# A change to a kernel

A Trainium2 kernel in raw Bass. Each change is traced through the code before it is run; then its result is given, and at the end why.

## The inputs

From the reference program:

~~~python
kernel_name = 'mk_gnn_resnorm_d4_gnn_r16_a645b5'
~~~

The reference program's inputs, by name, type and shape:

~~~text
x: float32 [3125, 64]
src: int32 [100000]
dst: int32 [100000]
edge_attr_4: float32 [100000, 4]
edge_type_9: int32 [100000]
node_vec: float32 [3125]
L0_gnn_Wq: float32 [64, 64]
L0_gnn_bq: float32 [64]
L0_gnn_Wk: float32 [64, 64]
L0_gnn_bk: float32 [64]
L0_gnn_Wv: float32 [64, 64]
L0_gnn_bv: float32 [64]
L0_gnn_Wo: float32 [64, 64]
L0_gnn_bo: float32 [64]
L0_gnn_Wf: float32 [64, 64]
L0_gnn_bf: float32 [64]
L0_gnn_gamma: float32 [64]
L0_gnn_beta: float32 [64]
L1_gnn_W: float32 [64, 64]
L1_gnn_We: float32 [3, 64]
L1_gnn_be: float32 [64]
L1_gnn_Wpre: float32 [192, 64]
L1_gnn_bpre: float32 [64]
L1_gnn_Wpost: float32 [832, 64]
L1_gnn_bpost: float32 [64]
L1_gnn_Wih: float32 [64, 192]
L1_gnn_bih: float32 [192]
L1_gnn_Whh: float32 [64, 192]
L1_gnn_bhh: float32 [192]
L2_gnn_W1a: float32 [64, 128]
L2_gnn_b1a: float32 [128]
L2_gnn_W1b: float32 [128, 128]
L2_gnn_b1b: float32 [128]
L2_gnn_W2a: float32 [128, 128]
L2_gnn_b2a: float32 [128]
L2_gnn_W2b: float32 [128, 128]
L2_gnn_b2b: float32 [128]
L2_gnn_Wlin: float32 [128, 64]
L2_gnn_blin: float32 [64]
L3_gnn_weights: float32 [3, 18, 64, 64]
L3_gnn_biases: float32 [3, 18, 64]
~~~

## The kernel

This version passes the check below. Parts that the changes do not touch are left out, as marked.

~~~python
from contextlib import ExitStack, nullcontext
import concourse.bass as bass
from concourse import mybir
F32 = mybir.dt.float32
BF16 = mybir.dt.bfloat16
I32 = mybir.dt.int32
I16 = mybir.dt.int16
U8 = mybir.dt.uint8
ALU = mybir.AluOpType
ACT = mybir.ActivationFunctionType
X_AXIS = mybir.AxisListType.X
P = 128
N, E, C, R = 3125, 100000, 64, 9
NB = 25
NP = NB * P
NV = N // NB
HEADS, HD = 4, 16
SLOTS = 16
SUB = 4
REC = 6
EP, EW = 80, 1250
ROW = 125
NROW = E // ROW
NSTAGE = 2
STEPS = 6400
SP_ = STEPS // P
HT, HI = 16, 25
GT = 9
GW = GT * P
KEY = 4096.0
BIG = 1.0e30
EPS = 1e-5
KV = 2 * C + 2
GROUPS = [list(range(g, min(g + 4, NB))) for g in range(0, NB, 4)]
PAIRS = [list(range(g, min(g + 2, NB))) for g in range(0, NB, 2)]
def build(nc, a, out):
    dram = lambda name, shape, dt=F32: nc.dram_tensor(name, shape, dt, kind="Internal").ap()
# ... lines 38 to 42 left out
    step_tab = dram("step_tab", [STEPS], I16)
# ... lines 44 to 50 left out
    with ExitStack() as ctx:
        sb = lambda name, shape, dt=F32: ctx.enter_context(nc.sbuf_tensor(name, shape, dt))
        sem = lambda name: ctx.enter_context(nc.semaphore(name))
        arena = sb("arena", [P, 26600])
        def at(off, parts, *shape, dt=F32):
            n = 1
            for s in shape:
                n *= s
            v = arena[0:parts, off:off + n]
            if dt != F32:
                v = v.bitcast(dt)
            if len(shape) == 2:
                v = v.rearrange("p (a b) -> p a b", b=shape[1])
            if len(shape) == 3:
                v = v.rearrange("p (a b c) -> p a b c", b=shape[1], c=shape[2])
            return v
# ... lines 67 to 78 left out
        G = [at(0, P, SLOTS, KV), at(2080, P, SLOTS, KV)]
        G1 = [at(0, P, SLOTS, C), at(2080, P, SLOTS, C)]
        G3 = [at(0, P, SLOTS, 2 * C), at(2080, P, SLOTS, 2 * C)]
        prod = at(4160, P, SLOTS, 2 * C)
        weighted = at(6208, P, SLOTS, C + HEADS)
        ownR = at(7296, P, NB, 3 * C)
        accV = at(12100, P, NB, C + HEADS)
        onehot = at(13800, P, 4 * GW, dt=BF16).rearrange("p (r s c) -> p r s c", r=2, s=4)
        colI = at(18408, P, GW // 2, dt=I16)
        atS = at(23450, P, NP // 2, dt=BF16)
        packed = at(25050, P, GW, dt=I32)
# ... lines 90 to 113 left out
        T1 = sb("T1", [P, NP])
        T2 = sb("T2", [P, NP])
        xN = sb("xN", [P, NB, C])
        x1R = sb("x1R", [P, NB, C])
        stepW = sb("step_word", [1, STEPS + 1], I16)
        stage = T2[:, 0:NSTAGE * 8 * C].rearrange("p (s b c) -> p s b c", s=NSTAGE, b=2)
        accT = sb("accT", [P, NB, R])
        histo = sb("histo", [P, NB * R])
        rec = [sb(f"rec{u}", [P, SLOTS, REC], I32) for u in range(2)]
        win = [sb(f"win{u}", [P, 1], I32) for u in range(2)]
        digit = sb("digit", [P, SLOTS])
        codes = sb("codes", [P, NB, 2])
        identB = sb("identB", [P, P], BF16)
        masks = [sb(f"mask{u}", [P, SLOTS])[:] for u in range(2)]
# ... lines 128 to 136 left out
        red = sb("red", [P, 2 * C + 4])
# ... lines 138 to 144 left out
        zerosb = sb("zerosb", [P, GW // 3], BF16)
        ident = sb("ident", [P, P])
# ... lines 147 to 149 left out
        slotF = sb("slotF", [P, SLOTS])
# ... lines 151 to 168 left out
        totI = sb("totI", [P, 3], I32)
# ... lines 170 to 194 left out
        tp = ctx.enter_context(nc.psum_tensor("tp", [P, 2, 512], F32))
        mm = ctx.enter_context(nc.psum_tensor("mm", [P, 2, 512], F32))
        l3 = ctx.enter_context(nc.psum_tensor("l3", [P, 3, 512], F32))
        hist = ctx.enter_context(nc.psum_tensor("hist", [P, 512], F32))
# ... lines 199 to 210 left out
        steps_done, steps_out, steps_in = sem("steps_done"), sem("steps_out"), sem("steps_in")
# ... lines 212 to 229 left out
        codes_done, codes_out = sem("codes_done"), sem("codes_out")
        col_ready = sem("col_ready")
        oh_ready, oh_summed = sem("oh_ready"), sem("oh_summed")
        a_copied, a_bytes = sem("a_copied"), sem("a_bytes")
        at_full, at_ready, at_out = sem("at_full"), sem("at_ready"), sem("at_out")
        at_in = [sem(f"at_in{k}") for k in range(5)]
        parts_ready, conv_full, conv_evac = sem("parts_ready"), sem("conv_full"), sem("conv_evac")
# ... lines 237 to 243 left out
            def __init__(self, name):
                self.win_ready = sem(name + "_win_ready")
                self.rec_landed = [sem(f"{name}_rec_landed{u}") for u in range(2)]
                self.rows_landed = [sem(f"{name}_rows_landed{u}") for u in range(2)]
                self.rec_used = sem(name + "_rec_used")
                self.free = sem(name + "_free")
        LOOP0, LOOP1, LOOP2, LOOP3 = (Gather(f"loop{n}") for n in range(4))
        block = ctx.enter_context(nc.Block())
        NCONST = 11
        NW = 42
        RANK_DVE = 12
        TP_H1 = 8 * len(GROUPS)
        MM_MLP = [2 * len(GROUPS) + 1 + len(GROUPS) + 3 * len(PAIRS), 5 * len(GROUPS) + 1 + len(GROUPS) - len(GROUPS) + 3 * len(PAIRS)]
        tmin_small = at(26575, EP, 10)
        hsrc_q = at(20250, ROW, NROW, dt=I32)
        WMAX = 64 * (NB - 1) + 32 + SLOTS
        block_of = lambda word: nc.s_assert_within(word >> 6, 0, NB - 1)
        finished = lambda word: nc.s_assert_within(word >> 6, 1, NB - 1)
        at_banks = [tp[:, 0], tp[:, 1], mm[:, 0], mm[:, 1]]
        conv_banks = [l3[:, 0], l3[:, 1], l3[:, 2], hist[:], mm[:, 1]]
        a_blk = T2[:, 0:3 * GW // 2].bitcast(BF16).rearrange("p (k c) -> p k c", k=3)
        K_, CNT_, START_, END_, DEG_, KEYN_, NKEY_, RANK_, RA_, RB_, DEGR_, PTR_, REM_, MAXD_, NIT_, ZP_, SAFE_, HAS_, RATIO_, MU_, VAR_, STD_, LOGD_, CNTT_ = range(24)
        S = lambda k: small[:, k, :]
        SI = lambda k: smallI[:, k, :]
        def bc(ap2, n):
            return ap2.unsqueeze(2).to_broadcast([ap2.shape[0], ap2.shape[1], n])
        def bm(ap2, n):
            return ap2.unsqueeze(1).to_broadcast([ap2.shape[0], n, ap2.shape[1]])
        @block.sync
        def _(sp):
            dma = sp.dma_start
            row = lambda v: v.rearrange("(a n) -> a n", a=1)
            dma(dst_sb, a["dst"].rearrange("(p n) -> p n", p=EP)).then_inc(edges_in, 16)
            dma(src_sb, a["src"].rearrange("(p n) -> p n", p=EP)).then_inc(edges_in, 16)
            dma(typ_sb, a["edge_type_9"].rearrange("(p n) -> p n", p=EP)).then_inc(edges_in, 16)
            dma(attr_sb, a["edge_attr_4"].rearrange("(p n) c -> p n c", p=EP)).then_inc(edges_in, 16)
            sp.wait_ge(pads_clear, 1)
            dma(xN[0:NV], a["x"].rearrange("(p b) c -> p b c", b=NB)).then_inc(x_in, 16)
            dma(nv[0:NV], a["node_vec"].rearrange("(p b) -> p b", b=NB)).then_inc(x_in, 16)
            sp.wait_ge(tmin_cast, 1)
            dma(tmin_tab.rearrange("(p n) -> p n", p=EP), tmin_small).then_inc(tmin_out, 16)
            sp.wait_ge(tmin_out, 16)
            dma(tminB, row(tmin_tab).to_broadcast([P, NROW])).then_inc(tmin_in, 16)
# ... lines 287 to 292 left out
            for k, pair in enumerate(PAIRS):
                s, b = k % NSTAGE, slice(pair[0], pair[-1] + 1)
                sp.wait_ge(stage_ready, k + 1)
                dma(kv_rows[:, b, 0:2 * C], stage[:, s, 0:len(pair), 0:2 * C]).then_inc(stage_out[s], 16)
                dma(own_rows[:, b, 0:2 * C], stage[:, s, 0:len(pair), 2 * C:]).then_inc(stage_out[s], 16)
            sp.wait_ge(start_done, 1)
            dma(start_tab[0:NP].rearrange("(p b) -> p b", b=NB), S(START_)).then_inc(start_out, 16)
            dma(start_tab[NP:].rearrange("(a n) -> a n", a=1), totF[0:1, 1:2]).then_inc(start_out, 16)
            sp.wait_ge(start_out, 32)
            dma(S(END_), start_tab[1:].rearrange("(p b) -> p b", b=NB)).then_inc(end_in, 16)
            sp.wait_ge(key_done, 1)
            dma(key_tab.rearrange("(p b) -> p b", b=NB), S(KEYN_)).then_inc(key_out, 16)
            sp.wait_ge(key_out, 16)
            dma(keyB, row(key_tab).to_broadcast([P, NP])).then_inc(key_in, 16)
            sp.wait_ge(codes_done, 1)
            dma(kv_rows[:, :, 2 * C:], codes[:]).then_inc(codes_out, 16)
            sp.wait_ge(info_out, 16 * NB)
            dma(infoR[:], info_tab.rearrange("(p b) c -> p b c", b=NB)).then_inc(info_in, 16)
            sp.wait_ge(steps_done, 1)
            dma(step_tab.rearrange("(p n) -> p n", p=P), tabI[:]).then_inc(steps_out, 16)
            sp.wait_ge(steps_out, 16)
            dma(stepW[:, 1:], row(step_tab)).then_inc(steps_in, 16)
            dma(hsrc, a["src"].rearrange("(p n) -> p n", p=ROW)).then_inc(hist_in, 16)
            dma(htyp, a["edge_type_9"].rearrange("(p n) -> p n", p=ROW)).then_inc(hist_in, 16)
            for b in range(NB):
                sp.wait_ge(at_ready, b + 2)
                dma(at_tab[b], atS).then_inc(at_out, 16)
            sp.wait_ge(hist_done, 1)
            dma(cnt_tab.rearrange("(p b) c -> p b c", b=NB),
# ... lines 322 to 325 left out
            with sp.If(big < 1):
                for s in range(2 * NB):
                    if s >= 5:
                        sp.wait_ge(conv_full, s - 4)
                    dma(atL[s % 5], at_tab[s % NB]).then_inc(at_in[s % 5], 16)
        @block.gpsimd
        def _(pool):
# ... lines 333 to 354 left out
            def gather(dst, table, index):
                return pool.indirect_dma_start(dst, None, table, offs(ap=index, axis=0))
            def scatter(table, index, src, **kw):
                return pool.indirect_dma_start(table, offs(ap=index, axis=0), src, None, **kw)
# ... lines 359 to 370 left out
            for b in range(NB):
                gather(ownR[:, b], own_tab, infoR[:, b, 0:1]).then_inc(own_in, 16)
            def gather_loop(L, buf, table):
                pairs = pool.value_load(totI[0:1, 0:1], min_val=HI + 1, max_val=STEPS // 2 - 1)
                pool.wait_ge(L.win_ready, 1)
                gather(rec[0][:].rearrange("p s c -> p (s c)"), rec_tab, win[0][:]).then_inc(L.rec_landed[0], 16)
                with pool.Fori(0, pairs) as i:
                    for u in range(2):
                        word = pool.value_load(stepW[0:1, bass.ds(2 * i + u + 1, 1)], min_val=0, max_val=WMAX)
                        left = word & 31
                        pool.wait_ge(L.rec_landed[u], 16 * (i + 1))
                        pool.wait_ge(L.free, 2 * i + u + 1)
                        pool.sem_inc(pool_steps, 1)
                        for s in range(SLOTS // SUB):
                            if s == 2:
                                pool.wait_ge(L.win_ready, 2 * i + u + 2)
                                pool.wait_ge(L.rec_used, 2 * i + u + 1)
                                pool.sem_inc(pool_steps, 1)
                                gather(rec[1 - u][:].rearrange("p s c -> p (s c)"), rec_tab,
                                       win[1 - u][:]).then_inc(L.rec_landed[1 - u], 16)
                            with (pool.If(left >= s * SUB + 1) if s else nullcontext()):
                                for j in range(s * SUB, s * SUB + SUB):
                                    gather(buf[u][:, j], table, rec[u][:, j, 0:1]).then_inc(
                                        L.rows_landed[u], 16)
                pool.wait_ge(L.rec_landed[0], 16 * (pairs + 1))
                pool.sem_inc(pool_steps, 1)
            pool.wait_ge(steps_in, 16)
            pool.iota(colI, pattern=[[1, GW]], base=0, channel_multiplier=0,
                      allow_small_or_imprecise_dtypes=True).then_inc(col_ready, 1)
            pool.wait_ge(w_spread, 1)
            pool.affine_select(out=Wslots[:], in_=Wslots[:], compare_op=ALU.is_ge, fill=0.0, base=0,
# ... lines 402 to 434 left out
        def _(pe):
            ring = {"tp": 0, "mm": 0}
            def transpose_group(aps):
                k = ring["tp"]
                if k >= 2:
                    pe.wait_ge(tp_evac, k - 1)
                for j, ap in enumerate(aps):
                    last = pe.transpose(tp[0:ap.shape[1], k % 2, j * P:(j + 1) * P], ap, ident[:])
                last.then_inc(tp_full, 1)
                ring["tp"] = k + 1
            def transpose_all(src, w=None):
                for g in GROUPS:
                    transpose_group([src(b) for b in g])
                pe.wait_ge(tp_evac, ring["tp"])
            def product_group(parts):
                k = ring["mm"]
                if k >= 2:
                    pe.wait_ge(mm_evac, k - 1)
                for rows, cols, terms in parts:
                    for t, (l, r) in enumerate(terms):
                        last = pe.matmul(mm[0:rows, k % 2, cols[0]:cols[1]], l, r,
                                         start=(t == 0), stop=(t == len(terms) - 1))
                last.then_inc(mm_full, 1)
                ring["mm"] = k + 1
# ... lines 459 to 476 left out
            pe.matmul(l3[:, 1, NB:2 * NB], bcast[:, 0], triE[:], start=True, stop=True)
            pe.matmul(l3[:, 1, 2 * NB:3 * NB], bcast[:, 1], ident[0:NB, 0:NB], start=True, stop=True).then_inc(
                cum_full, 1)
            def clear_counts():
                for j in range(3):
                    pe.matmul(l3[:, j, 0:GW // 3], zerosb[:, 0:P], zerosb[:], start=True, stop=True)
            def transpose_counts(done):
                pe.wait_ge(at_ready, done)
                pe.wait_ge(a_bytes, done)
                for t in range(NB):
                    bank = at_banks[t // 8].bitcast(BF16)
                    k, c = divmod(t, GT)
                    last = pe.transpose(bank[:, (t % 8) * P:(t % 8 + 1) * P], a_blk[:, k, c * P:(c + 1) * P], identB[:])
                last.then_inc(at_full, 1)
            pe.wait_ge(tp_evac, ring["tp"])
            pe.wait_ge(mm_evac, ring["mm"])
            pe.wait_ge(steps_in, 16)
            pe.wait_ge(oh_ready, 1)
            clear_counts()
            pe.drain().then_inc(at_full, 1)
            pairs = pe.value_load(totI[0:1, 0:1], min_val=HI + 1, max_val=STEPS // 2 - 1)
            with pe.Fori(0, pairs) as i:
                for u in range(2):
                    word = pe.value_load(stepW[0:1, bass.ds(2 * i + u + 1, 1)], min_val=0, max_val=WMAX)
                    new = word & 32
                    with pe.If(new > 0):
                        pe.wait_ge(a_copied, finished(word))
                        clear_counts()
                    for q in range(4):
                        pe.wait_ge(oh_ready, 8 * i + 4 * u + q + 2)
                        for j in range(4):
                            for b3 in range(3):
                                last = pe.matmul(l3[:, b3, 0:GW // 3], identB[:],
                                                 onehot[:, q % 2, j, b3 * (GW // 3):(b3 + 1) * (GW // 3)],
                                                 start=False, stop=True, skip_group_check=True)
                        last.then_inc(oh_summed, 1)
                    with pe.If(new > 0):
                        transpose_counts(finished(word))
            transpose_counts(NB)
# ... lines 516 to 529 left out
            def step1(i, u, with_hist):
                pe.wait_ge(attrs_ready, 2 * i + u + 1)
                pe.matmul(tp[0:3 * SLOTS, u, 0:P], eam[u].rearrange("p s k -> p (s k)"), ident[:],
                          start=True, stop=True).then_inc(attrsT_full, 1)
                pe.wait_ge(attrsT_ready, 2 * i + u + 1)
                pe.wait_ge(h_ready, 2 * i + u + 1)
                for j in range(2):
                    last = pe.matmul(mm[:, j, :], eaT[u], Wslots[:, 8 * j:8 * j + 8].rearrange("p s c -> p (s c)"),
                                     start=True, stop=True)
                last.then_inc(edge_terms, 1)
                for q in range(4 if with_hist else 0):
                    pe.wait_ge(hist_oh, 8 * i + 4 * u + q + 2)
                    for j in range(4):
                        last = pe.matmul(hist[:, 0:NB * R], oh_lo[:, q % 2, j], oh_hi[:, q % 2, j],
                                         start=False, stop=True, skip_group_check=True)
                    last.then_inc(hist_mm, 1)
                pe.wait_ge(sq_ready, 2 * i + u + 1)
                pe.wait_ge(sums_used, 2 * i + u + 1)
                for s in range(SLOTS):
                    last = pe.matmul(l3[:, u, 0:2 * C], ident[:], hh[u][:, s], start=(s == 0), stop=(s == SLOTS - 1))
                last.then_inc(sums_full, 1)
            pe.wait_ge(mm_evac, ring["mm"])
            pe.wait_ge(w_diag, 1)
            pe.wait_ge(hist_oh, 1)
            pe.matmul(hist[:, 0:NB * R], zerosb[:, 0:P], zerosb[:, 0:NB * R], start=True, stop=True)
            pe.matmul(l3[:, 1, 0:2 * C], zerosb[:, 0:P], zerosb[:, 0:2 * C], start=True, stop=True).then_inc(sums_full, 1)
            pairs = pe.value_load(totI[0:1, 0:1], min_val=HI + 1, max_val=STEPS // 2 - 1)
            with pe.Fori(0, HI) as i:
                for u in range(2):
                    step1(i, u, True)
# ... lines 560 to 582 left out
            def mlp(Wa, Wb, src, rows):
                transpose_all(src)
                for g in GROUPS:
                    product_group([(P, (0, P * len(g)), [(Wa[:], T1[0:rows, g[0] * P:(g[-1] + 1) * P])])])
                first = ring["mm"] - len(GROUPS)
                for n, g in enumerate(GROUPS):
                    pe.wait_ge(mm_evac, first + n + 1)
                    product_group([(P, (0, P * len(g)), [(Wb[:], T2[:, g[0] * P:(g[-1] + 1) * P])])])
                pe.wait_ge(mm_evac, ring["mm"])
# ... lines 592 to 627 left out
        def _(act):
            row = lambda v: v.rearrange("(a n) -> a n", a=1)
            ring = {"tp": 0, "mm": 0, "q": 0}
            def copy_transposed(dst, n, width):
                k = ring["tp"]
                act.wait_ge(tp_full, k + 1)
                act.activation(dst, tp[0:width, k % 2, 0:n], ACT.Copy).then_inc(tp_evac, 1)
                ring["tp"] = k + 1
            def copy_all(dst, width):
                for g in GROUPS:
                    copy_transposed(dst[0:width, g[0] * P:(g[-1] + 1) * P], P * len(g), width)
            def asked():
                act.wait_ge(act_q, ring["q"] + 1)
                ring["q"] += 1
            n = 0
            def w(dst, src):
                nonlocal n
                act.dma_start(dst, src).then_inc(w_in, 16)
                n += 1
# ... lines 647 to 680 left out
            for b in range(RANK_DVE, NB):
                act.activation(junk_act, keyB, ACT.Sign, bias=S(NKEY_)[:, b:b + 1], accum_out=S(RANK_)[:, b:b + 1])
                last = act.drain()
            last.then_inc(rank_act, 1)
            def copy_counts(done):
                act.activation(packed.rearrange("p (a c) -> p a c", a=3), l3[:, :, 0:GW // 3], ACT.Copy)
                act.drain().then_inc(a_copied, 1)
                act.wait_ge(at_full, done)
                act.activation(a_blk, packed.bitcast(U8).rearrange("p (c k) -> p k c", k=4)[:, 0:3],
                               ACT.Copy).then_inc(a_bytes, 1)
            def copy_tiles(done):
                act.wait_ge(at_out, 16 * done)
                act.wait_ge(at_full, done + 1)
                for j, bank in enumerate(at_banks):
                    n = min(8 * P, NP - 8 * P * j)
                    last = act.activation(atS[:, 8 * P * j:8 * P * j + n], bank[:, 0:n // 2].bitcast(BF16), ACT.Copy)
                last.then_inc(at_ready, 1)
            act.wait_ge(steps_in, 16)
            act.drain().then_inc(at_ready, 1)
            act.drain().then_inc(at_out, 16)
            pairs = act.value_load(totI[0:1, 0:1], min_val=HI + 1, max_val=STEPS // 2 - 1)
            with act.Fori(0, pairs) as i:
                for u in range(2):
                    word = act.value_load(stepW[0:1, bass.ds(2 * i + u + 1, 1)], min_val=0, max_val=WMAX)
                    new = word & 32
                    with act.If(new > 0):
                        act.wait_ge(oh_summed, 8 * i + 4 * u + 2)
                        copy_counts(finished(word))
                    act.wait_ge(score_ready, 2 * i + u + 1)
                    act.activation(expd[u][:], score[u][:], ACT.Exp, scale=1.0 / 8.0).then_inc(exp_ready, 1)
                    with act.If(new > 0):
                        copy_tiles(finished(word))
            act.wait_ge(oh_summed, 8 * pairs + 2)
            copy_counts(NB)
            copy_tiles(NB)
            copy_all(T1, C)
            def std(first=True):
                asked()
                act.activation(S(STD_), S(VAR_), ACT.Sqrt, bias=epsb[:], scale=1.0 / C).then_inc(act_r, 1)
            std()
            std()
            copy_all(T2, C)
            pairs = act.value_load(totI[0:1, 0:1], min_val=HI + 1, max_val=STEPS // 2 - 1)
            with act.Fori(0, pairs) as i:
                for u in range(2):
                    act.wait_ge(attrsT_full, 2 * i + u + 1)
# ... lines 727 to 729 left out
                    for dst, bias, ready in ((hmax[u], neg[u], hmax_ready), (hmin[u], pos[u], hmin_ready)):
                        for s in range(SLOTS):
                            last = act.activation(dst[:, s], hh[u][:, s, 0:C], ACT.Identity, bias=bias[:, s:s + 1])
                        last.then_inc(ready, 1)
            asked()
            act.activation(S(LOGD_), S(LOGD_), ACT.Ln, bias=ones[:, 0:1]).then_inc(act_r, 1)
            asked()
            act.activation(agg[:, :, 3], accS2, ACT.Sqrt, bias=epsb[:]).then_inc(act_r, 1)
            for h in range(2):
                copy_all(aggT[h], P)
# ... lines 740 to 762 left out
        def _(dve):
# ... lines 764 to 766 left out
            def mm_take(fn):
                k = ring["mm"]
                dve.wait_ge(mm_full, k + 1)
                fn(mm[:, k % 2]).then_inc(mm_evac, 1)
                ring["mm"] = k + 1
            def ask(ins):
                ins.then_inc(act_q, 1)
                ring["q"] += 1
                dve.wait_ge(act_r, ring["q"])
# ... lines 776 to 778 left out
            dve.memset(Wabm[C:C + 1, 0:2 * C], 0.0)
            dve.memset(zerosb[:], 0.0)
            dve.memset(codes[:], 1.0)
            dve.memset(stepW[:, 0:1], 0.0)
            dve.memset(totF[:, 1:2], float(E))
            dve.memset(epsb[:], EPS)
            dve.memset(accT[:], 0.0)
# ... lines 786 to 928 left out
            stt(out=code, in0=code, scalar=float(R), in1=htyp, op0=ALU.mult, op1=ALU.add)
            d().then_inc(hist_oh, 1)
            landed = [dve.alloc_register(f"rows_expected{u}") for u in range(2)]
            def wait_rows(L, i, u):
                left = dve.value_load(stepW[0:1, bass.ds(2 * i + u + 1, 1)], min_val=0, max_val=WMAX) & 31
                fours = dve.snap(((left + 3) >> 2) + (left < 1))
                dve.reg_add(landed[u], landed[u], dve.snap(fours * 64))
                dve.wait_ge(L.rows_landed[u], dve.snap(landed[u]))
            def begin_loop(L):
                for u in range(2):
                    dve.reg_mov(landed[u], 0)
                for u in range(2):
                    blk = block_of(dve.value_load(stepW[0:1, u + 1:u + 2], min_val=0, max_val=WMAX))
                    next_window(L, u, blk)
                d().then_inc(L.rec_used, 1)
                d().then_inc(L.free, 2)
            def next_window(L, u, blk):
                p_ = small[:, PTR_, bass.ds(blk, 1)]
                ts(win[u][:], p_, float(E), None, op0=ALU.min)
                d()
                ts(p_, p_, float(SLOTS), None, op0=ALU.add)
                d().then_inc(L.win_ready, 1)
            def step_head(L, i, u):
                blk = block_of(dve.value_load(stepW[0:1, bass.ds(2 * i + u + 1, 1)], min_val=0, max_val=WMAX))
                ahead = block_of(dve.value_load(stepW[0:1, bass.ds(2 * i + u + 3, 1)], min_val=0, max_val=WMAX))
                dve.wait_ge(L.rec_landed[u], 16 * (i + 1))
                next_window(L, u, ahead)
                mask = masks[u]
                r_ = small[:, REM_, bass.ds(blk, 1)]
                ts(mask, slotF[:], r_, None, op0=ALU.is_lt)
                d()
                ts(r_, r_, -float(SLOTS), None, op0=ALU.add)
                return blk
            def reset_loop():
                dve.tensor_copy(S(PTR_), infoR[:, :, 1])
                dve.tensor_copy(S(REM_), S(DEGR_))
            flat = lambda ap: ap.rearrange("p s c -> p (s c)")
            dve.wait_ge(steps_in, 16)
            dve.wait_ge(own_in, 16 * NB)
            dve.memset(accV, 0.0)
# ... lines 969 to 971 left out
            begin_loop(LOOP0)
            dve.wait_ge(steps_in, 16)
            dve.wait_ge(col_ready, 1)
            d().then_inc(oh_summed, 2)
            d().then_inc(oh_ready, 1)
            def step0(i, u):
                blk = step_head(LOOP0, i, u)
                tt(eqt[:], bm(rec[u][:, :, 5], R), bc(relF[:], SLOTS), ALU.is_equal)
                d()
                tt(eqt[:], eqt[:], bm(masks[u], R), ALU.mult)
                d()
                red_(redt[:], eqt[:], X_AXIS, ALU.add)
                d()
                t_ = accT[:, bass.ds(blk, 1), :]
                tt(t_, t_, redt[:].unsqueeze(1), ALU.add)
                wait_rows(LOOP0, i, u)
                q_ = ownR[:, bass.ds(blk, 1), 0:C].to_broadcast([P, SLOTS, C])
                tt(prod[:, :, 0:C], G[u][:, :, 0:C], q_, ALU.mult).then_inc(LOOP0.rec_used, 1)
                d()
                red_(score[u][:], prod[:, :, 0:C].rearrange("p s (h c) -> p s h c", h=HEADS), X_AXIS, ALU.add)
                d()
                ts(score[u][:], score[u][:], -40.0, 40.0, op0=ALU.max, op1=ALU.min).then_inc(score_ready, 1)
                tt(digit[:], G[u][:, :, 2 * C + 1], masks[u], ALU.mult)
                d()
                for q in range(4):
                    dve.wait_ge(oh_summed, 8 * i + 4 * u + q + 1)
                    for j in range(4):
                        s = 4 * q + j
                        last = ts(onehot[:, q % 2, j], colI, G[u][:, s, 2 * C:2 * C + 1], digit[:, s:s + 1],
                                  op0=ALU.is_equal, op1=ALU.mult)
                    last.then_inc(oh_ready, 1)
                dve.wait_ge(exp_ready, 2 * i + u + 1)
                e_ = weighted[:, :, C:C + HEADS]
                tt(e_, expd[u][:], bc(masks[u], HEADS), ALU.mult)
                d()
                tt(weighted[:, :, 0:C].rearrange("p s (h c) -> p s h c", h=HEADS),
                   G[u][:, :, C:2 * C].rearrange("p s (h c) -> p s h c", h=HEADS),
                   e_.unsqueeze(3).to_broadcast([P, SLOTS, HEADS, HD]), ALU.mult)
                d()
                red_(red[:, 0:C + HEADS], weighted.rearrange("p s c -> p c s"), X_AXIS, ALU.add)
                d()
                v_ = accV[:, bass.ds(blk, 1), :]
                tt(v_, v_, red[:, 0:C + HEADS].unsqueeze(1), ALU.add)
                d().then_inc(LOOP0.free, 1)
            pairs = dve.value_load(totI[0:1, 0:1], min_val=HI + 1, max_val=STEPS // 2 - 1)
            with dve.Fori(0, pairs) as i:
                for u in range(2):
                    step0(i, u)
            dve.wait_ge(LOOP0.rec_landed[0], 16 * (pairs + 1))
            dve.wait_ge(at_full, NB + 1)
            dve.wait_ge(at_out, 16 * (NB + 1))
            dve.memset(T2[C:C + 1], 1.0)
            flat3 = lambda ap: ap.rearrange("p b c -> p (b c)")
            scr = prod.rearrange("p s c -> p (s c)")[:, 0:NB * C].rearrange("p (b c) -> p b c", c=C)
            def layernorm(dst, src, dfin=True):
                red_(S(MU_), src, X_AXIS, ALU.add)
                d()
# ... lines 1029 to 1089 left out
            d().then_inc(h_ready, 1)
            d().then_inc(sums_used, 1)
            def add_step(g, u):
                blk = block_of(dve.value_load(stepW[0:1, bass.ds(g, 1)], min_val=0, max_val=WMAX))
                row_of = lambda acc: acc[:, bass.ds(blk, 1), :]
                dve.wait_ge(sums_full, g + 1)
                v_ = row_of(accS)
                tt(v_, v_, l3[:, u:u + 1, 0:2 * C], ALU.add).then_inc(sums_used, 1)
                dve.wait_ge(hmax_ready, g + 1)
                red_(red[:, 0:C], hmax[u].rearrange("p s c -> p c s"), X_AXIS, ALU.max)
                dve.wait_ge(hmin_ready, g + 1)
                red_(red[:, C:2 * C], hmin[u].rearrange("p s c -> p c s"), X_AXIS, ALU.min)
                d()
                v_ = row_of(accMx)
                tt(v_, v_, red[:, 0:C].unsqueeze(1), ALU.max)
                v_ = row_of(accMn)
                tt(v_, v_, red[:, C:2 * C].unsqueeze(1), ALU.min)
            def step1(i, u, with_hist):
                blk = step_head(LOOP1, i, u)
                ea = rec[u][:].bitcast(F32)
                tt(ewm[u], ea[:, :, 4], masks[u], ALU.mult)
                ts(neg[u], masks[u], 1.0, BIG, op0=ALU.subtract, op1=ALU.mult)
                ts(pos[u], masks[u], 1.0, -BIG, op0=ALU.subtract, op1=ALU.mult)
                d()
                tt(eam[u], ea[:, :, 1:4], bc(ewm[u], 3), ALU.mult).then_inc(attrs_ready, 1)
                h = hh[u][:, :, 0:C]
                wait_rows(LOOP1, i, u)
                tt(h, G1[u], aR[:, bass.ds(blk, 1), :].to_broadcast([P, SLOTS, C]), ALU.add).then_inc(
                    LOOP1.rec_used, 1)
                d().then_inc(LOOP1.free, 1)
                tt(h, h, bc(ewm[u], C), ALU.mult)
                d()
                dve.wait_ge(edge_terms, 2 * i + u + 1)
                tt(h, h, mm[:].rearrange("p a (s c) -> p (a s) c", c=C), ALU.add).then_inc(h_ready, 1)
                for q in range(4 if with_hist else 0):
                    dve.wait_ge(hist_mm, 8 * i + 4 * u + q + 1)
                    for j in range(4):
                        t = bass.ds(16 * (2 * i + u) + 4 * q + j, 1)
                        ts(oh_lo[:, q % 2, j], laneI[0:ROW], part[:, t], None, op0=ALU.is_equal)
                        last = ts(oh_hi[:, q % 2, j], codeI[0:ROW], code[:, t], None, op0=ALU.is_equal)
                    last.then_inc(hist_oh, 1)
                add_step(2 * i + u, 1 - u)
            with dve.Fori(0, HI) as i:
                for u in range(2):
                    step1(i, u, True)
            with dve.Fori(HI, pairs) as i:
# ... lines 1136 to 1138 left out
            add_step(2 * pairs, 1)
            dve.wait_ge(hist_mm, 8 * HI + 2)
            dve.tensor_copy(histo[:], hist[:, 0:NB * R]).then_inc(hist_done, 1)
            dve.wait_ge(LOOP1.rec_landed[0], 16 * (pairs + 1))
            ts(S(HAS_), S(DEGR_), 0.0, None, op0=ALU.is_gt)
            ts(S(LOGD_), S(DEGR_), 1.0, None, op0=ALU.max)
# ... lines 1145 to 1197 left out
            def sum_loop(L, buf, acc, w):
                for u in range(2):
                    dve.memset(buf[u], 0.0)
                dve.memset(acc, 0.0)
                begin_loop(L)
                pairs = dve.value_load(totI[0:1, 0:1], min_val=HI + 1, max_val=STEPS // 2 - 1)
                with dve.Fori(0, pairs) as i:
                    for u in range(2):
                        blk = step_head(L, i, u)
                        wait_rows(L, i, u)
                        tt(prod[:, :, 0:w], buf[u], bc(masks[u], w), ALU.mult).then_inc(L.rec_used, 1)
                        d()
                        red_(red[:, 0:w], prod[:, :, 0:w].rearrange("p s c -> p c s"), X_AXIS, ALU.add)
                        d()
                        v_ = acc[:, bass.ds(blk, 1), :]
                        tt(v_, v_, red[:, 0:w].unsqueeze(1), ALU.add)
                        d().then_inc(L.free, 1)
                dve.wait_ge(L.rec_landed[0], 16 * (pairs + 1))
                reset_loop()
            def conv_sums(c, src, parts, acc, w):
# ... lines 1218 to 1286 left out
INPUTS = ["x", "src", "dst", "edge_attr_4", "edge_type_9", "node_vec",
# ... lines 1288 to 1291 left out
def kernel(**inputs):
# ... lines 1293 to 1298 left out
    for name in INPUTS:
        v = np.ascontiguousarray(inputs[name])
        arrays["in_" + name] = v
        args[name] = nc.dram_tensor("in_" + name, v.shape, mb.dt.from_np(v.dtype), kind="ExternalInput").ap()
    out = nc.dram_tensor("out_0", (N, C), mb.dt.float32, kind="ExternalOutput").ap()
# ... lines 1304 to 1307 left out
~~~

## The check

Each version is built for the chip and then run in the instruction-level simulator with its race detector on. The run must end, and the outputs must be finite and agree with the reference within bounds. A version can fail by a data race, a semaphore race, a deadlock, NaN or inf, wrong values, a read of memory that it has not written, or a refusal by the build. The simulator fills memory that was never written with NaN and refuses most reads of bytes that still belong to an earlier tile.

## Change 1, to the kernel above

~~~diff
--- before.py
+++ after.py
@@ -80,9 +80,10 @@
         G1 = [at(0, P, SLOTS, C), at(2080, P, SLOTS, C)]
         G3 = [at(0, P, SLOTS, 2 * C), at(2080, P, SLOTS, 2 * C)]
         prod = at(4160, P, SLOTS, 2 * C)
-        weighted = at(6208, P, SLOTS, C + HEADS)
+        weighted = [at(6208, P, SLOTS, C + HEADS), at(21754, P, SLOTS, C + HEADS)]
         ownR = at(7296, P, NB, 3 * C)
         accV = at(12100, P, NB, C + HEADS)
+        onehotA = at(19450, P, 4 * GW // 2, dt=BF16).rearrange("p (s c) -> p s c", s=4)
         onehot = at(13800, P, 4 * GW, dt=BF16).rearrange("p (r s c) -> p r s c", r=2, s=4)
         colI = at(18408, P, GW // 2, dt=I16)
         atS = at(23450, P, NP // 2, dt=BF16)
@@ -115,13 +116,15 @@
         T2 = sb("T2", [P, NP])
         xN = sb("xN", [P, NB, C])
         x1R = sb("x1R", [P, NB, C])
-        stepW = sb("step_word", [1, STEPS + 1], I16)
+        stepW = sb("step_word", [1, STEPS], I16)
         stage = T2[:, 0:NSTAGE * 8 * C].rearrange("p (s b c) -> p s b c", s=NSTAGE, b=2)
         accT = sb("accT", [P, NB, R])
         histo = sb("histo", [P, NB * R])
         rec = [sb(f"rec{u}", [P, SLOTS, REC], I32) for u in range(2)]
         win = [sb(f"win{u}", [P, 1], I32) for u in range(2)]
-        digit = sb("digit", [P, SLOTS])
+        digit = [sb(f"digit{u}", [P, SLOTS])[:] for u in range(2)]
+        negdigit = [sb(f"negdigit{u}", [P, 4])[:] for u in range(2)]
+        negcode = [sb(f"negcode{u}", [P, 4])[:] for u in range(2)]
         codes = sb("codes", [P, NB, 2])
         identB = sb("identB", [P, P], BF16)
         masks = [sb(f"mask{u}", [P, SLOTS])[:] for u in range(2)]
@@ -230,6 +233,8 @@
         codes_done, codes_out = sem("codes_done"), sem("codes_out")
         col_ready = sem("col_ready")
         oh_ready, oh_summed = sem("oh_ready"), sem("oh_summed")
+        ohA_operands, ohA_ready, ohA_summed = sem("ohA_operands"), sem("ohA_ready"), sem("ohA_summed")
+        weighted_ready, weighted_sums = sem("weighted_ready"), sem("weighted_sums")
         a_copied, a_bytes = sem("a_copied"), sem("a_bytes")
         at_full, at_ready, at_out = sem("at_full"), sem("at_ready"), sem("at_out")
         at_in = [sem(f"at_in{k}") for k in range(5)]
@@ -261,6 +266,8 @@
         finished = lambda word: nc.s_assert_within(word >> 6, 1, NB - 1)
         at_banks = [tp[:, 0], tp[:, 1], mm[:, 0], mm[:, 1]]
         conv_banks = [l3[:, 0], l3[:, 1], l3[:, 2], hist[:], mm[:, 1]]
+        distance = T1[:, 0:GW]
+        wsum = [hist[:, 0:C + HEADS], hist[:, 256:256 + C + HEADS]]
         a_blk = T2[:, 0:3 * GW // 2].bitcast(BF16).rearrange("p (k c) -> p k c", k=3)
         K_, CNT_, START_, END_, DEG_, KEYN_, NKEY_, RANK_, RA_, RB_, DEGR_, PTR_, REM_, MAXD_, NIT_, ZP_, SAFE_, HAS_, RATIO_, MU_, VAR_, STD_, LOGD_, CNTT_ = range(24)
         S = lambda k: small[:, k, :]
@@ -311,7 +318,7 @@
             sp.wait_ge(steps_done, 1)
             dma(step_tab.rearrange("(p n) -> p n", p=P), tabI[:]).then_inc(steps_out, 16)
             sp.wait_ge(steps_out, 16)
-            dma(stepW[:, 1:], row(step_tab)).then_inc(steps_in, 16)
+            dma(stepW[:], row(step_tab)).then_inc(steps_in, 16)
             dma(hsrc, a["src"].rearrange("(p n) -> p n", p=ROW)).then_inc(hist_in, 16)
             dma(htyp, a["edge_type_9"].rearrange("(p n) -> p n", p=ROW)).then_inc(hist_in, 16)
             for b in range(NB):
@@ -371,12 +378,12 @@
             for b in range(NB):
                 gather(ownR[:, b], own_tab, infoR[:, b, 0:1]).then_inc(own_in, 16)
             def gather_loop(L, buf, table):
-                pairs = pool.value_load(totI[0:1, 0:1], min_val=HI + 1, max_val=STEPS // 2 - 1)
+                pairs = pool.value_load(totI[0:1, 0:1], min_val=HI + 1, max_val=STEPS // 2 - 8)
                 pool.wait_ge(L.win_ready, 1)
                 gather(rec[0][:].rearrange("p s c -> p (s c)"), rec_tab, win[0][:]).then_inc(L.rec_landed[0], 16)
                 with pool.Fori(0, pairs) as i:
                     for u in range(2):
-                        word = pool.value_load(stepW[0:1, bass.ds(2 * i + u + 1, 1)], min_val=0, max_val=WMAX)
+                        word = pool.value_load(stepW[0:1, bass.ds(2 * i + u, 1)], min_val=0, max_val=WMAX)
                         left = word & 31
                         pool.wait_ge(L.rec_landed[u], 16 * (i + 1))
                         pool.wait_ge(L.free, 2 * i + u + 1)
@@ -493,23 +500,32 @@
             pe.wait_ge(steps_in, 16)
             pe.wait_ge(oh_ready, 1)
             clear_counts()
+            pe.matmul(wsum[1], zerosb[:, 0:P], zerosb[:, 0:C + HEADS], start=True, stop=True)
+            pe.drain().then_inc(weighted_sums, 1)
             pe.drain().then_inc(at_full, 1)
-            pairs = pe.value_load(totI[0:1, 0:1], min_val=HI + 1, max_val=STEPS // 2 - 1)
+            pairs = pe.value_load(totI[0:1, 0:1], min_val=HI + 1, max_val=STEPS // 2 - 8)
             with pe.Fori(0, pairs) as i:
                 for u in range(2):
-                    word = pe.value_load(stepW[0:1, bass.ds(2 * i + u + 1, 1)], min_val=0, max_val=WMAX)
+                    word = pe.value_load(stepW[0:1, bass.ds(2 * i + u, 1)], min_val=0, max_val=WMAX)
                     new = word & 32
                     with pe.If(new > 0):
                         pe.wait_ge(a_copied, finished(word))
                         clear_counts()
                     for q in range(4):
-                        pe.wait_ge(oh_ready, 8 * i + 4 * u + q + 2)
+                        if q < 3:
+                            pe.wait_ge(oh_ready, 6 * i + 3 * u + q + 2)
+                        else:
+                            pe.wait_ge(ohA_ready, 2 * i + u + 1)
                         for j in range(4):
+                            hot = onehot[:, (u + q) % 2, j] if q < 3 else onehotA[:, j]
                             for b3 in range(3):
-                                last = pe.matmul(l3[:, b3, 0:GW // 3], identB[:],
-                                                 onehot[:, q % 2, j, b3 * (GW // 3):(b3 + 1) * (GW // 3)],
+                                last = pe.matmul(l3[:, b3, 0:GW // 3], identB[:], hot[:, b3 * (GW // 3):(b3 + 1) * (GW // 3)],
                                                  start=False, stop=True, skip_group_check=True)
-                        last.then_inc(oh_summed, 1)
+                        last.then_inc(oh_summed if q < 3 else ohA_summed, 1)
+                    pe.wait_ge(weighted_ready, 2 * i + u + 1)
+                    for s in range(SLOTS):
+                        last = pe.matmul(wsum[u], ident[:], weighted[u][:, s], start=(s == 0), stop=(s == SLOTS - 1))
+                    last.then_inc(weighted_sums, 1)
                     with pe.If(new > 0):
                         transpose_counts(finished(word))
             transpose_counts(NB)
@@ -553,7 +569,7 @@
             pe.wait_ge(hist_oh, 1)
             pe.matmul(hist[:, 0:NB * R], zerosb[:, 0:P], zerosb[:, 0:NB * R], start=True, stop=True)
             pe.matmul(l3[:, 1, 0:2 * C], zerosb[:, 0:P], zerosb[:, 0:2 * C], start=True, stop=True).then_inc(sums_full, 1)
-            pairs = pe.value_load(totI[0:1, 0:1], min_val=HI + 1, max_val=STEPS // 2 - 1)
+            pairs = pe.value_load(totI[0:1, 0:1], min_val=HI + 1, max_val=STEPS // 2 - 8)
             with pe.Fori(0, HI) as i:
                 for u in range(2):
                     step1(i, u, True)
@@ -698,19 +714,29 @@
             act.wait_ge(steps_in, 16)
             act.drain().then_inc(at_ready, 1)
             act.drain().then_inc(at_out, 16)
-            pairs = act.value_load(totI[0:1, 0:1], min_val=HI + 1, max_val=STEPS // 2 - 1)
+            pairs = act.value_load(totI[0:1, 0:1], min_val=HI + 1, max_val=STEPS // 2 - 8)
             with act.Fori(0, pairs) as i:
                 for u in range(2):
-                    word = act.value_load(stepW[0:1, bass.ds(2 * i + u + 1, 1)], min_val=0, max_val=WMAX)
+                    word = act.value_load(stepW[0:1, bass.ds(2 * i + u, 1)], min_val=0, max_val=WMAX)
                     new = word & 32
                     with act.If(new > 0):
-                        act.wait_ge(oh_summed, 8 * i + 4 * u + 2)
+                        act.wait_ge(ohA_summed, 2 * i + u + 1)
                         copy_counts(finished(word))
                     act.wait_ge(score_ready, 2 * i + u + 1)
                     act.activation(expd[u][:], score[u][:], ACT.Exp, scale=1.0 / 8.0).then_inc(exp_ready, 1)
+                    act.wait_ge(ohA_operands, 2 * i + u + 1)
+                    act.wait_ge(ohA_summed, 2 * i + u + 1)
+                    for j in range(4):
+                        act.activation(distance, colI, ACT.Abs, bias=negcode[u][:, j:j + 1])
+                        act.drain()
+                        last = act.activation(onehotA[:, j], distance, ACT.Relu, scale=negdigit[u][:, j:j + 1],
+                                              bias=digit[u][:, SLOTS - 4 + j:SLOTS - 3 + j])
+                        if j < 3:
+                            act.drain()
+                    last.then_inc(ohA_ready, 1)
                     with act.If(new > 0):
                         copy_tiles(finished(word))
-            act.wait_ge(oh_summed, 8 * pairs + 2)
+            act.wait_ge(ohA_summed, 2 * pairs + 1)
             copy_counts(NB)
             copy_tiles(NB)
             copy_all(T1, C)
@@ -720,7 +746,7 @@
             std()
             std()
             copy_all(T2, C)
-            pairs = act.value_load(totI[0:1, 0:1], min_val=HI + 1, max_val=STEPS // 2 - 1)
+            pairs = act.value_load(totI[0:1, 0:1], min_val=HI + 1, max_val=STEPS // 2 - 8)
             with act.Fori(0, pairs) as i:
                 for u in range(2):
                     act.wait_ge(attrsT_full, 2 * i + u + 1)
@@ -779,7 +805,6 @@
             dve.memset(Wabm[C:C + 1, 0:2 * C], 0.0)
             dve.memset(zerosb[:], 0.0)
             dve.memset(codes[:], 1.0)
-            dve.memset(stepW[:, 0:1], 0.0)
             dve.memset(totF[:, 1:2], float(E))
             dve.memset(epsb[:], EPS)
             dve.memset(accT[:], 0.0)
@@ -929,17 +954,32 @@
             stt(out=code, in0=code, scalar=float(R), in1=htyp, op0=ALU.mult, op1=ALU.add)
             d().then_inc(hist_oh, 1)
             landed = [dve.alloc_register(f"rows_expected{u}") for u in range(2)]
-            def wait_rows(L, i, u):
-                left = dve.value_load(stepW[0:1, bass.ds(2 * i + u + 1, 1)], min_val=0, max_val=WMAX) & 31
+            before = dve.alloc_register("word_before")
+            word = [dve.alloc_register(f"word{u}") for u in range(2)]
+            ahead = [dve.alloc_register(f"word_ahead{u}") for u in range(2)]
+            block_in = lambda reg: nc.s_assert_within(dve.snap(reg) >> 6, 0, NB - 1)
+            def load_word(reg, g):
+                w = dve.value_load(stepW[0:1, bass.ds(g, 1)], min_val=0, max_val=WMAX)
+                dve.reg_mov(reg, dve.snap(w))
+            def expect_rows(u):
+                left = dve.snap(word[u]) & 31
                 fours = dve.snap(((left + 3) >> 2) + (left < 1))
                 dve.reg_add(landed[u], landed[u], dve.snap(fours * 64))
+            def wait_rows(L, u):
                 dve.wait_ge(L.rows_landed[u], dve.snap(landed[u]))
+            def prepare_step(g, u):
+                load_word(ahead[u], g + 2)
+                expect_rows(u)
+            def end_step(u):
+                dve.reg_mov(before, word[u])
+                dve.reg_mov(word[u], ahead[u])
             def begin_loop(L):
+                dve.reg_mov(before, 0)
                 for u in range(2):
                     dve.reg_mov(landed[u], 0)
-                for u in range(2):
-                    blk = block_of(dve.value_load(stepW[0:1, u + 1:u + 2], min_val=0, max_val=WMAX))
-                    next_window(L, u, blk)
+                    load_word(word[u], u)
+                    next_window(L, u, block_in(word[u]))
+                prepare_step(0, 0)
                 d().then_inc(L.rec_used, 1)
                 d().then_inc(L.free, 2)
             def next_window(L, u, blk):
@@ -949,13 +989,11 @@
                 ts(p_, p_, float(SLOTS), None, op0=ALU.add)
                 d().then_inc(L.win_ready, 1)
             def step_head(L, i, u):
-                blk = block_of(dve.value_load(stepW[0:1, bass.ds(2 * i + u + 1, 1)], min_val=0, max_val=WMAX))
-                ahead = block_of(dve.value_load(stepW[0:1, bass.ds(2 * i + u + 3, 1)], min_val=0, max_val=WMAX))
+                blk = block_in(word[u])
                 dve.wait_ge(L.rec_landed[u], 16 * (i + 1))
-                next_window(L, u, ahead)
-                mask = masks[u]
+                next_window(L, u, block_in(ahead[u]))
                 r_ = small[:, REM_, bass.ds(blk, 1)]
-                ts(mask, slotF[:], r_, None, op0=ALU.is_lt)
+                ts(masks[u], slotF[:], r_, None, op0=ALU.is_lt)
                 d()
                 ts(r_, r_, -float(SLOTS), None, op0=ALU.add)
                 return blk
@@ -984,42 +1022,49 @@
                 d()
                 t_ = accT[:, bass.ds(blk, 1), :]
                 tt(t_, t_, redt[:].unsqueeze(1), ALU.add)
-                wait_rows(LOOP0, i, u)
+                add_weighted(2 * i + u, 1 - u)
+                wait_rows(LOOP0, u)
                 q_ = ownR[:, bass.ds(blk, 1), 0:C].to_broadcast([P, SLOTS, C])
                 tt(prod[:, :, 0:C], G[u][:, :, 0:C], q_, ALU.mult).then_inc(LOOP0.rec_used, 1)
+                prepare_step(2 * i + u + 1, 1 - u)
                 d()
                 red_(score[u][:], prod[:, :, 0:C].rearrange("p s (h c) -> p s h c", h=HEADS), X_AXIS, ALU.add)
                 d()
                 ts(score[u][:], score[u][:], -40.0, 40.0, op0=ALU.max, op1=ALU.min).then_inc(score_ready, 1)
-                tt(digit[:], G[u][:, :, 2 * C + 1], masks[u], ALU.mult)
-                d()
-                for q in range(4):
-                    dve.wait_ge(oh_summed, 8 * i + 4 * u + q + 1)
+                tt(digit[u], G[u][:, :, 2 * C + 1], masks[u], ALU.mult)
+                ts(negcode[u], G[u][:, SLOTS - 4:, 2 * C], -1.0, None, op0=ALU.mult)
+                d()
+                ts(negdigit[u], digit[u][:, SLOTS - 4:], -1.0, None, op0=ALU.mult).then_inc(ohA_operands, 1)
+                for q in range(3):
+                    dve.wait_ge(oh_summed, 6 * i + 3 * u + q + 1)
                     for j in range(4):
                         s = 4 * q + j
-                        last = ts(onehot[:, q % 2, j], colI, G[u][:, s, 2 * C:2 * C + 1], digit[:, s:s + 1],
+                        last = ts(onehot[:, (u + q) % 2, j], colI, G[u][:, s, 2 * C:2 * C + 1], digit[u][:, s:s + 1],
                                   op0=ALU.is_equal, op1=ALU.mult)
                     last.then_inc(oh_ready, 1)
                 dve.wait_ge(exp_ready, 2 * i + u + 1)
-                e_ = weighted[:, :, C:C + HEADS]
+                e_ = weighted[u][:, :, C:C + HEADS]
                 tt(e_, expd[u][:], bc(masks[u], HEADS), ALU.mult)
                 d()
-                tt(weighted[:, :, 0:C].rearrange("p s (h c) -> p s h c", h=HEADS),
+                tt(weighted[u][:, :, 0:C].rearrange("p s (h c) -> p s h c", h=HEADS),
                    G[u][:, :, C:2 * C].rearrange("p s (h c) -> p s h c", h=HEADS),
-                   e_.unsqueeze(3).to_broadcast([P, SLOTS, HEADS, HD]), ALU.mult)
-                d()
-                red_(red[:, 0:C + HEADS], weighted.rearrange("p s c -> p c s"), X_AXIS, ALU.add)
-                d()
-                v_ = accV[:, bass.ds(blk, 1), :]
-                tt(v_, v_, red[:, 0:C + HEADS].unsqueeze(1), ALU.add)
+                   e_.unsqueeze(3).to_broadcast([P, SLOTS, HEADS, HD]), ALU.mult).then_inc(weighted_ready, 1)
+                end_step(u)
                 d().then_inc(LOOP0.free, 1)
-            pairs = dve.value_load(totI[0:1, 0:1], min_val=HI + 1, max_val=STEPS // 2 - 1)
+            def add_weighted(g, u):
+                dve.wait_ge(weighted_sums, g + 1)
+                v_ = accV[:, bass.ds(block_in(before), 1), :]
+                tt(v_, v_, wsum[u].unsqueeze(1), ALU.add)
+            pairs = dve.value_load(totI[0:1, 0:1], min_val=HI + 1, max_val=STEPS // 2 - 8)
             with dve.Fori(0, pairs) as i:
                 for u in range(2):
                     step0(i, u)
             dve.wait_ge(LOOP0.rec_landed[0], 16 * (pairs + 1))
+            add_weighted(2 * pairs, 1)
+            d()
             dve.wait_ge(at_full, NB + 1)
             dve.wait_ge(at_out, 16 * (NB + 1))
+            dve.memset(T1[C:C + 1], 1.0)
             dve.memset(T2[C:C + 1], 1.0)
             flat3 = lambda ap: ap.rearrange("p b c -> p (b c)")
             scr = prod.rearrange("p s c -> p (s c)")[:, 0:NB * C].rearrange("p (b c) -> p b c", c=C)
@@ -1090,7 +1135,7 @@
             d().then_inc(h_ready, 1)
             d().then_inc(sums_used, 1)
             def add_step(g, u):
-                blk = block_of(dve.value_load(stepW[0:1, bass.ds(g, 1)], min_val=0, max_val=WMAX))
+                blk = block_in(before)
                 row_of = lambda acc: acc[:, bass.ds(blk, 1), :]
                 dve.wait_ge(sums_full, g + 1)
                 v_ = row_of(accS)
@@ -1113,9 +1158,10 @@
                 d()
                 tt(eam[u], ea[:, :, 1:4], bc(ewm[u], 3), ALU.mult).then_inc(attrs_ready, 1)
                 h = hh[u][:, :, 0:C]
-                wait_rows(LOOP1, i, u)
+                wait_rows(LOOP1, u)
                 tt(h, G1[u], aR[:, bass.ds(blk, 1), :].to_broadcast([P, SLOTS, C]), ALU.add).then_inc(
                     LOOP1.rec_used, 1)
+                prepare_step(2 * i + u + 1, 1 - u)
                 d().then_inc(LOOP1.free, 1)
                 tt(h, h, bc(ewm[u], C), ALU.mult)
                 d()
@@ -1129,6 +1175,7 @@
                         last = ts(oh_hi[:, q % 2, j], codeI[0:ROW], code[:, t], None, op0=ALU.is_equal)
                     last.then_inc(hist_oh, 1)
                 add_step(2 * i + u, 1 - u)
+                end_step(u)
             with dve.Fori(0, HI) as i:
                 for u in range(2):
                     step1(i, u, True)
@@ -1200,17 +1247,19 @@
                     dve.memset(buf[u], 0.0)
                 dve.memset(acc, 0.0)
                 begin_loop(L)
-                pairs = dve.value_load(totI[0:1, 0:1], min_val=HI + 1, max_val=STEPS // 2 - 1)
+                pairs = dve.value_load(totI[0:1, 0:1], min_val=HI + 1, max_val=STEPS // 2 - 8)
                 with dve.Fori(0, pairs) as i:
                     for u in range(2):
                         blk = step_head(L, i, u)
-                        wait_rows(L, i, u)
+                        wait_rows(L, u)
                         tt(prod[:, :, 0:w], buf[u], bc(masks[u], w), ALU.mult).then_inc(L.rec_used, 1)
+                        prepare_step(2 * i + u + 1, 1 - u)
                         d()
                         red_(red[:, 0:w], prod[:, :, 0:w].rearrange("p s c -> p c s"), X_AXIS, ALU.add)
                         d()
                         v_ = acc[:, bass.ds(blk, 1), :]
                         tt(v_, v_, red[:, 0:w].unsqueeze(1), ALU.add)
+                        end_step(u)
                         d().then_inc(L.free, 1)
                 dve.wait_ge(L.rec_landed[0], 16 * (pairs + 1))
                 reset_loop()
~~~

### Trace

1. The hunks, in order.
- Arena: `weighted` becomes two buffers, words 6208–7296 and 21754–22842. `onehotA` takes 19450–21754.
- `stepW` loses its leading pad. `digit` is doubled; `negdigit` and `negcode` are new, a few dozen bytes.
- New semaphores: `ohA_operands`, `ohA_ready`, `ohA_summed`, `weighted_ready`, `weighted_sums`.
- `distance` is T1[:, 0:1152]; `wsum` is two regions of the `hist` PSUM bank.
- SP: the DMA fills all of `stepW`. Pool: the index drops its +1, and the bound on `pairs` becomes STEPS // 2 - 8.
- PE: a zero matmul to `wsum[1]`, a seed of `weighted_sums`, three groups on `oh_ready`, a fourth on `ohA_ready`, then 16 identity matmuls into `wsum[u]`.
- ACT: builds `onehotA` with Abs and Relu, and its count waits move to `ohA_summed`.
- DVE: the step word is kept in registers, the one-hot loop has three groups, the weighted sum moves to `add_weighted`, and T1's row C is set to 1.0 after the loop.
- LOOP1 and `sum_loop` take the register scheme.

2. Arena sums. `onehotA` is 4 × 1152 bf16 = 2304 words, 19450 + 2304 = 21754. `weighted[1]` is 16 × 68 = 1088 words, ending at 22842. `colI` ends at 18984 and `atS` starts at 23450, so none of the printed loop-0 buffers overlaps. `hsrc_q` at 20250–21050 lies under `onehotA`. It appears to belong to the histogram preparation, whose lines are left out, as are the addresses of `part` and `code`. No finding can rest there.

3. Step words. Do the registers name the same blocks? Formerly step g read index g+1, with index 0 as the pad; now it reads index g of the unpadded array. `begin_loop` loads words 0 and 1, and `prepare_step(0, 0)` loads word 2 into `ahead[0]`. Step 0 uses word 0, then `prepare_step(1, 1)` loads word 3 and counts the rows of word 1. `end_step(0)` sets `before` to word 0 and `word[0]` to word 2. Step 1 thus sees `before` = word 0, `word[1]` = word 1, `ahead[1]` = word 3. At step 2, `word[0]` is word 2 and `ahead[0]` is word 4, loaded by `prepare_step(2, 0)`. The largest index is about 2*pairs + 2, at most 6386 with pairs at 3192, below 6400. This closes.

4. The three-group ring on `onehot`. DVE seeds `d().then_inc(oh_summed, 2)` and `d().then_inc(oh_ready, 1)`. For group n = 3g + q, DVE waits for `oh_summed` ≥ n + 1, that is, for group n − 2 to be consumed. The slot is (u + q) % 2: step 0 gives 0, 1, 0; step 1 gives 1, 0, 1. Slots alternate without a repeat, so depth two is right. PE waits for `oh_ready` ≥ n + 2, which counts the seed plus group n. Closes at `dve.wait_ge(oh_summed, 6 * i + 3 * u + q + 1)`.

5. The `wsum` bank. The Trainium skill's PSUM page counts a collision per bank and quadrant, so the two halves of `hist` are one hazard. DVE at step g reads `wsum[1-u]` after `weighted_sums` ≥ g + 1. PE writes `wsum[u]` only after `weighted_ready` ≥ g + 1, which DVE raises later in step g, with drains after the read. The seed makes `weighted_sums` 1 before step 0, when the zeroed `wsum[1]` is added to block 0. The first matmul of each sum has start, the other group in the bank is already finished, and its data stays. Closes.

6. The ring on `onehotA`. This one crosses ACT and PE, so its start value matters.
 - ACT, before writing: `act.wait_ge(ohA_operands, 2 * i + u + 1)` and `act.wait_ge(ohA_summed, 2 * i + u + 1)`.
 - ACT, after writing: `last.then_inc(ohA_ready, 1)`.
 - PE, before reading: `pe.wait_ge(ohA_ready, 2 * i + u + 1)`.
 - PE, after reading: `last.then_inc(oh_summed if q < 3 else ohA_summed, 1)`.
 With i = 0, u = 0, ACT wants `ohA_summed` ≥ 1 before its first write. PE raises `ohA_summed` to 1 only after its q = 3 matmuls, and those wait for `ohA_ready` ≥ 1, which only ACT raises, after that write.

7. Is there a seed elsewhere? The wait form 2i + u + 1 presumes one, as does the end wait `act.wait_ge(ohA_summed, 2 * pairs + 1)`, since PE increments only 2*pairs times. The candidates:
 - PE's prologue seeds `weighted_sums` and `at_full` through drains.
 - ACT's prologue has `act.drain().then_inc(at_ready, 1)` and `act.drain().then_inc(at_out, 16)`.
 - DVE's lines after `begin_loop(LOOP0)` raise `oh_summed` by 2 and `oh_ready` by 1.
 - The left-out lines are untouched and predate the name `ohA_summed`, which the diff itself declares.
 In the diff the name occurs in the declaration, PE's increment and ACT's three waits. No seed exists.

8. Following the stop. DVE step 0 raises `score_ready` and `ohA_operands`, and fills three groups. PE consumes q = 0, 1, 2, which brings `oh_summed` to 5, then stops on `ohA_ready` ≥ 1. ACT has already raised `exp_ready`, so DVE finishes `weighted[0]` and raises `weighted_ready`. In step 1 DVE reaches `add_weighted(1, 0)` and waits for `weighted_sums` ≥ 2; its value is 1 and PE, stopped earlier in its stream, cannot raise it. ACT stays at `ohA_summed` ≥ 1. If step 0's word had the new bit, ACT would stop at the same value even earlier. Each engine runs its own stream in order, so nothing behind these waits can release them. The cycle does not depend on timing.

9. Remaining places, briefly.
 - `distance` overwrites T1, including row C, and `dve.memset(T1[C:C + 1], 1.0)` restores it. The memset follows the last ACT access through `ohA_ready`, PE and `weighted_sums`.
 - Abs of (column − code), then Relu of digit − digit × distance, gives digit at distance 0 and 0 from distance 1 on, so the values are right.
 - Within a step `act.drain()` separates Abs from Relu, and Relu from the next Abs.
 - ACT's read of `colI` follows `col_ready` through DVE and `ohA_operands`.
 - `scale` and `bias` are [128, 1] operands, which the Trainium skill's ScalarE page allows.

10. Weighing. The layout of `part` and `code` is open, but a clash there would show only in the histogram of LOOP1, after loop 0. The unseeded `ohA_summed` stops the first step of loop 0 on every schedule, ahead of any output. The forecast is that the run hangs, with ACT waiting for `ohA_summed` and PE for `ohA_ready`.

Verdict before the run: it deadlocks (chance of passing: 3 in 100).

### Result

The version deadlocked.

~~~text
DeadlockException: Deadlock detected!
simulate(): machine quiescent with 41 timeline(s) still parked — deadlock:
  core 0 I-126: parked on SemWait { wait: SyncWait { sync_type: semaphore, id: 180, ant_name: Some("at_ready"), wait_mode: sem_ge_imm, wait_value: Some(2), wait_reg: None }, receive_overhead_ns: 0 }
  core 0 I-1967: parked on SemWait { wait: SyncWait { sync_type: semaphore, id: 173, ant_name: Some("ohA_ready"), wait_mode: sem_ge_reg, wait_value: None, wait_reg: Some("PE_tmp_1964") }, receive_overhead_ns: 29 }
~~~

## Trying a fix

Steps 6 to 8 found this: `ohA_summed` has no seed. PE is I-1967, parked on `ohA_ready`; SP is I-126, waiting for `at_ready` to reach 2, its first `b + 2`, as a consequence. Only two of 41 timelines are shown, so ACT's wait is not printed.

~~~diff
--- before.py
+++ after.py
@@ -503,4 +503,5 @@
             pe.matmul(wsum[1], zerosb[:, 0:P], zerosb[:, 0:C + HEADS], start=True, stop=True)
             pe.drain().then_inc(weighted_sums, 1)
+            pe.drain().then_inc(ohA_summed, 1)
             pe.drain().then_inc(at_full, 1)
             pairs = pe.value_load(totI[0:1, 0:1], min_val=HI + 1, max_val=STEPS // 2 - 8)
~~~

The PE seed lets ACT write `onehotA` at step 0; at step g the count g + 1 then means that g earlier fourth groups were consumed, and the final count is `2 * pairs + 1`. All increments stay on PE, in order. The wait inside the `new` branch has the same form. The remaining risk is a second fault behind the hang, above all arena use by `part` or `code`, whose addresses are left out. Chance of passing: 88 in 100.

The patched version passed the check.

The pass confirms the missing seed: with one PE line added, the run ended with agreeing outputs; the patched version was not run on a chip. The patch cures the fault and keeps the whole change. It adds one drain to PE's prologue and leaves the loop as it is. The same seed on a drain in ACT's prologue would also meet the count. The placement of `part` and `code` was not tested alone.

## Why change 1 failed

The rule is in the code: a free-slot wait that asks for 1 before first use needs a seed of 1. Before the change all four groups used `oh_summed`, which DVE seeded with `d().then_inc(oh_summed, 2)`; the new one-slot ring got no seed. A chip would hang too: the Trainium skill's page on debugging hangs lists unsatisfiable semaphore waits as a cause of hangs.

The trace in hindsight. Steps 6 and 7 decided it: the two crossed waits at g = 0, and the count of the places where `ohA_summed` occurs, one increment against three waits. Both hold, and so does step 8, which follows the stop to DVE.

Step 2 left `hsrc_q` under `onehotA` open, because the lines on `part` and `code` are left out. The patched version leaves that layout alone and passed, so the check found no fault in it. The closures in steps 3, 4, 5 and 9 concern lines which the patch also leaves unchanged, and they agree with its pass.

To carry over. When one group of a seeded ring moves to another engine with its own semaphores, evaluate each new wait at the first trip and find an increment that can meet it without first depending on that same wait. For a free-slot wait at first use, that increment is a seed from before the loop. Check that a final wait for all groups equals the seed plus the loop's increments.
